# A change to a kernel

A Trainium2 kernel in raw Bass. Each change is traced through the code before it is run; then its result is given, and at the end why.

## The inputs

The reference program's inputs, by name, type and shape:

~~~text
L0_attn_x: float32 [4, 1024, 128]
L0_attn_ln1_w: float32 [128]
L0_attn_ln1_b: float32 [128]
L0_attn_ln2_w: float32 [128]
L0_attn_ln2_b: float32 [128]
L0_attn_time_decay: float32 [128]
L0_attn_time_first: float32 [128]
L0_attn_tmk: float32 [128]
L0_attn_tmv: float32 [128]
L0_attn_tmr: float32 [128]
L0_attn_att_kw: float32 [128, 128]
L0_attn_att_vw: float32 [128, 128]
L0_attn_att_rw: float32 [128, 128]
L0_attn_att_ow: float32 [128, 128]
L0_attn_f_tmk: float32 [128]
L0_attn_f_tmr: float32 [128]
L0_attn_f_kw: float32 [512, 128]
L0_attn_f_rw: float32 [128, 128]
L0_attn_f_vw: float32 [128, 512]
L0_ffn_Wr: float32 [8, 128]
L0_ffn_W1: float32 [8, 512, 128]
L0_ffn_b1: float32 [8, 512]
L0_ffn_W2: float32 [8, 128, 512]
L0_ffn_b2: float32 [8, 128]
~~~

## The kernel

This version passes the check below. Parts that the changes do not touch are left out, as marked.

~~~python
import numpy as np
import concourse.bass as bass
from concourse import mybir
from contextlib import ExitStack
P = 128
BATCH, TIME, CH = 4, 1024, 128
TOK = 512
NT = TOK // P
CHUNKS = BATCH * TIME // TOK
PAIR = TIME // TOK
EXP = 8
HID = 512
HC = HID // P
EPS = 1e-5
NEG_BIG = -1e38
MASKED = -3e38
(LN1_W, LN1_B, LN2_W, LN2_B, DECAY, FIRST, TMK, TMV, TMR, F_TMK, F_TMR) = range(11)
VECTORS = 11
PROJ = ("k", "v", "r", "o", "fr")
PAIRS = HC // 2
CUT = 3
SPLIT = (("PV", "PV"), ("PV", "PV"), ("PV", "PV"), ("PV", "AP"),
         ("AV", "AP"), ("AV", "AP"), ("AV", "AP"), ("AV", "AP"))
def pair_count(rounds, takes, e=EXP, j=0):
    flat = [how for pairs in SPLIT for how in pairs][:e * PAIRS + j]
    return sum(rounds in (None, r) and takes in (None, t) for r, t in flat)
EVENTS = dict(
    up_done=EXP * HC, y_done=EXP, k_ps=1, v_ps=1, r_ps=1, xnT_ps=1, zT_ps=1, router_ps=1, logit_ps=1, wT_ps=1,
    o_ps=1, h2T_ps=1, fr_ps=1, fk_ps=HC, fv_ps=1, fin_ps=1,
    gelu_done=EXP * HC, k_sb=1, v_sb=1, h1_ready=1, logitT_sb=1, exp_done=1, rt_ready=1, ed_ready=1, wT_sb=1,
    h2_ready=1, th_ready=1, x_hi_ready=1, act_hi=pair_count("A", None), relu_done=HC, kk_ready=HC,
    y_taken=EXP, xsplit=1, dve_lo=pair_count(None, "V"), stat1=1, norm1=1, mix1=1, args_ready=1, logit_sb=1, ed_arg=1, w_ready=1,
    rw_ready=1, bb_ready=1, x1_ready=1, stat2=1, norm2=1, mix2=1, fin_ready=1, out_ready=1,
    moe_added=EXP - 1, rstd1=1, rstd2=1, n2_ready=1, den_ready=1, xs_ready=1,
    pool_hi=pair_count("P", None), pool_lo=pair_count(None, "P"),
    x_loaded=16, w_stored=16, w_spread_a=16, w_spread_b=16, out_stored=16,
)
AHEAD = dict(
    tensor=("fin_ps", "fk_ps", "fv_ps", "o_ps"), vector=("fin_ready", "mix2", "out_ready"),
    gpsimd=("moe_added",), sync=("out_stored",),
)
def build(nc, x, vec, projs, fk, fv, wr, w1, b1, w2, b2, out):
    f32, f32r = mybir.dt.float32, mybir.dt.float32r
    ALU, ACT, AX = mybir.AluOpType, mybir.ActivationFunctionType, mybir.AxisListType
    ctx = ExitStack()
    with ctx:
        def sb(name, shape, dt=f32):
            return ctx.enter_context(nc.sbuf_tensor(name, shape, dt))
        def sem(name):
            return ctx.enter_context(nc.semaphore(name))
# ... lines 51 to 57 left out
        w1_hi, w1_lo = sb("w1_hi", [P, EXP, HID], f32r), sb("w1_lo", [P, EXP, HID], f32r)
        w2_hi, w2_lo = sb("w2_hi", [P, EXP, HID], f32r), sb("w2_lo", [P, EXP, HID], f32r)
# ... lines 60 to 63 left out
        neg_half, euler = sb("neg_half", [P, NT]), sb("euler", [P, NT])
        x_tok = [sb(f"x_tok{i}", [P, NT, CH]) for i in range(2)]
        xn_tok = [sb(f"xn_tok{i}", [P, NT, CH]) for i in range(2)]
        z_tok = sb("z_tok", [P, NT, CH])
        x1_tok = sb("x1_tok", [P, NT, CH])
        z2_tok = z_tok
        xs_tok = sb("xs_tok", [P, NT, CH])
        bn1, bn2 = sb("bn1", [P, NT, 6]), sb("bn2", [P, NT, 6])
        mv1, mv2 = sb("mv1", [P, NT, 2]), sb("mv2", [P, NT, 2])
        ve1, ve2 = sb("ve1", [P, NT]), sb("ve2", [P, NT])
        ra, rb, rz = sb("ra", [P, NT]), sb("rb", [P, NT]), sb("rz", [P, NT])
# ... lines 75 to 88 left out
        w_bc = sb("w_bc", [P, EXP, TOK])
# ... lines 90 to 92 left out
        h2 = [sb(f"h2_{i}", [P, 1 + TOK]) for i in range(2)]
# ... lines 94 to 98 left out
        ex = sb("ex", [P, 4, TOK])
# ... lines 100 to 109 left out
        def bank(name):
            return ctx.enter_context(nc.psum_tensor(name, [P, TOK], f32))
        H = [bank(f"ps_h{i}") for i in range(3)]
        Y = bank("ps_y")
        A = [bank(f"ps_a{i}") for i in range(4)]
        FK_BANKS = (2, 3, 1, 2)
        w_dram = nc.dram_tensor("w_scratch", [CHUNKS, EXP, TOK], f32, kind="Internal").ap()
        x_t = x.rearrange("(q n p) c -> q p n c", n=NT, p=P)
        out_t = out.rearrange("(q n p) c -> q p n c", n=NT, p=P)
        S = {name: sem(name) for name in EVENTS}
        vec_in, wr_in, late_in = sem("vec_in"), sem("wr_in"), sem("late_in")
        const_ready, dve_const, negw_ready = sem("const_ready"), sem("dve_const"), sem("negw_ready")
        wr_rounded, wr_split = sem("wr_rounded"), sem("wr_split")
        UNITS = 2 * EXP
        unit_in = [sem(f"unit_in{u}") for u in range(UNITS)]
        roundings, logit_turns = sem("roundings"), sem("logit_turns")
        unit_rounded, unit_split = sem("unit_rounded"), sem("unit_split")
        def unit_raw(u):
            return ex[:, u % 12, :] if u % 12 < 4 else w_bc[:, u - 4, :]
        def unit_part(u, w1_part, w2_part):
            return (w2_part if u % 2 else w1_part)[:, u // 2, :]
        dve_step, pool_step, act_step = sem("dve_step"), sem("pool_step"), sem("act_step")
        def until_hi(eng, b, off, e, j):
            by = SPLIT[e][j][0]
            until(eng, {"A": "act_hi", "P": "pool_hi"}[by], b, off, pair_count(by, None, e, j) + 1)
        def until_lo(eng, b, off, e, j):
            by = SPLIT[e][j][1]
            until(eng, {"V": "dve_lo", "P": "pool_lo"}[by], b, off, pair_count(None, by, e, j) + 1)
        def until(eng, name, b, off, k):
            n = EVENTS[name]
            least = n * off + k
            ahead = n if any(name in names for names in AHEAD.values()) else 0
            if isinstance(b, int):
                if PAIR * n * b + least > 0:
                    eng.wait_ge(S[name], PAIR * n * b + least + ahead)
            else:
                assert least + ahead > 0, (name, off, k)
                eng.wait_ge(S[name], b * (PAIR * n) + (least + ahead))
        def signal_ahead(eng, which):
            for name in AHEAD[which]:
                eng.sem_inc(S[name], EVENTS[name])
        half_step = [0]
        def steps(eng, own):
            count = [0]
            def step(ins):
                count[0] += 1
                ins.then_inc(own, 1)
                return count[0]
            def after(n):
                if n:
                    eng.wait_ge(own, n)
            def restart():
                if count[0]:
                    eng.wait_ge(own, count[0])
                    eng.sem_clear(own)
                    count[0] = 0
                    half_step[0] = 0
            return step, after, restart
        def schedule(eng, slot, restart=None):
            for e in range(CUT):
                slot(0, 0, e)
            if restart:
                restart()
            with eng.Fori(0, CHUNKS // PAIR - 1) as b:
                for off, es in ((0, range(CUT, EXP)), (1, range(EXP)), (2, range(CUT))):
                    for e in es:
                        slot(b, off, e)
                if restart:
                    restart()
            last = CHUNKS // PAIR - 1
            for off, es in ((0, range(CUT, EXP)), (1, range(EXP))):
                for e in es:
                    slot(last, off, e)
        def has(b, off):
            return not isinstance(b, int) or 0 <= PAIR * b + off < CHUNKS
        def bcast(t):
            return t[:].rearrange("p (n o) -> p n o", o=1).to_broadcast([P, NT, EXP])
        block = ctx.enter_context(nc.Block())
        @block.sync
        def _(sp):
            signal_ahead(sp, "sync")
            sp.dma_start(x_tok[0][:], x_t[0]).then_inc(S["x_loaded"], 16)
            sp.dma_start(vec_sb[:], vec).then_inc(vec_in, 16)
            sp.dma_start(wr_sb[:], wr).then_inc(wr_in, 16)
            def load_unit(u):
                sp.dma_start(unit_raw(u), unit_part(u, w1, w2)).then_inc(unit_in[u], 16)
            def spread(q, half):
                name = ("w_spread_a", "w_spread_b")[half]
                until(sp, "y_taken", 0, q - 1, EXP // 2 * (half + 1))
                es = slice(half * EXP // 2, (half + 1) * EXP // 2)
                sp.dma_start(w_bc[:, es, :], w_dram[q:q + 1, es, :].to_broadcast([P, EXP // 2, TOK]))\
                  .then_inc(S[name], 16)
            def keep_w(q):
                until(sp, "wT_sb", 0, q, 1)
                sp.dma_start(w_dram[q], wT[:]).then_inc(S["w_stored"], 16)
                until(sp, "w_stored", 0, q, 16)
            def load(q):
                until(sp, "xs_ready", 0, q - 2, 1)
                until(sp, "x_loaded", 0, q - 1, 16)
                sp.dma_start(x_tok[q % 2][:], x_t[q]).then_inc(S["x_loaded"], 16)
            def store(q):
                until(sp, "out_ready", 0, q, 1)
                sp.dma_start(out_t[q], xs_tok[:]).then_inc(S["out_stored"], 16)
            for u in range(2):
                load_unit(u)
            sp.dma_start(b1_sb[:], b1).then_inc(vec_in, 16)
            sp.dma_start(b2_sb[:], b2).then_inc(vec_in, 16)
            for u in range(2, 8):
                load_unit(u)
            load(1)
            for u in range(8, 12):
                load_unit(u)
            for u in range(12, UNITS):
                sp.wait_ge(unit_split, u - 12 + 1)
                load_unit(u)
            keep_w(0)
            sp.wait_ge(unit_split, 8)
            spread(0, 0)
            sp.wait_ge(unit_split, 12)
            spread(0, 1)
            for q in range(CHUNKS):
                if q > 0:
                    store(q - 1)
                if q + 1 < CHUNKS:
                    if q + 2 < CHUNKS:
                        load(q + 2)
                    keep_w(q + 1)
                    spread(q + 1, 0)
                    spread(q + 1, 1)
            store(CHUNKS - 1)
            until(sp, "out_stored", 0, CHUNKS - 1, 16)
        @block.tensor
        def _(pe):
            def split_mm(dst, w_h, w_l, a_h, a_l):
                nc.tensor.matmul(dst, w_h, a_h, start=True, stop=False)
                nc.tensor.matmul(dst, w_h, a_l, start=False, stop=False)
                return nc.tensor.matmul(dst, w_l, a_h, start=False, stop=True)
            def up(b, off, e):
                for m in range(HC):
                    i = HC * e + m
                    if i == 0:
                        until(pe, "xsplit", b, off, 1)
                    if i >= 3:
                        until(pe, "gelu_done", b, off, i - 2)
                    else:
                        until(pe, "gelu_done", b, off - 1, (31, 32, 30)[i])
                    cols = slice(m * P, (m + 1) * P)
                    split_mm(H[i % 3][:], w1_hi[:, e, cols], w1_lo[:, e, cols], x_hi[off % 2][:],
                             x_lo[off % 2][:]).then_inc(S["up_done"], 1)
            def down(b, off, e):
                until(pe, "y_taken", b, off, e)
                for m in range(HC):
                    if m % 2 == 0:
                        until_lo(pe, b, off, e, m // 2)
                    w_h, w_l = (t[:, e, m * P:(m + 1) * P] for t in (w2_hi, w2_lo))
                    nc.tensor.matmul(Y[:], w_h, g_hi[:, e % 2, m, :], start=(m == 0), stop=False)
                    nc.tensor.matmul(Y[:], w_h, g_lo[:, e % 2, m, :], start=False, stop=False)
                    last = nc.tensor.matmul(Y[:], w_l, g_hi[:, e % 2, m, :], start=False, stop=(m == HC - 1))
                last.then_inc(S["y_done"], 1)
            def turn(dst, src, name):
                for n in range(NT):
                    last = nc.tensor.transpose(dst[:, n * P:(n + 1) * P], src(n), ident[:])
                last.then_inc(S[name], 1)
            def front(b, off):
                until(pe, "norm1", b, off, 1)
                until(pe, "relu_done", b, off - 2, HC)
                turn(A[2], lambda n: xn_tok[off % 2][:, n, :], "xnT_ps")
                turn(A[3], lambda n: z_tok[:, n, :], "zT_ps")
            def router(b, off):
                until(pe, "xsplit", b, off, 1)
                until(pe, "out_ready", b, off - 2, 1)
                split_mm(A[1][0:EXP, :], wr_hi[:], wr_lo[:], x_hi[off % 2][:], x_lo[off % 2][:])\
                    .then_inc(S["router_ps"], 1)
            def turn_logits(b, off):
                until(pe, "logitT_sb", b, off, 1)
                pe.sem_inc(logit_turns, 1)
                for n in range(NT):
                    last = nc.tensor.transpose(A[1][:, n * EXP:(n + 1) * EXP], logitT[:, n * P:(n + 1) * P],
                                               ident[0:EXP, 0:EXP])
                last.then_inc(S["logit_ps"], 1)
            def turn_w(b, off):
                until(pe, "w_ready", b, off, 1)
                for n in range(NT):
                    last = nc.tensor.transpose(A[1][0:EXP, n * P:(n + 1) * P], w_tok[:, n, :], ident[:])
                last.then_inc(S["wT_ps"], 1)
            def channel_out(b, off):
                until(pe, *(("v_sb", b, off + 1, 1) if has(b, off + 1) else ("relu_done", b, off, HC - 1)))
                for j in range(HC):
                    until(pe, "kk_ready", b, off, j + 1)
                    last = nc.tensor.matmul(A[1][:], fv_sb[:, j, :], kk[:, j, :], start=(j == 0), stop=(j == HC - 1))
                last.then_inc(S["fv_ps"], 1)
            def finish_turn(b, off):
                until(pe, "fin_ready", b, off, 1)
                turn(A[1], lambda n: fin[:, n * P:(n + 1) * P], "fin_ps")
            def slot(b, off, e):
                first = isinstance(b, int) and PAIR * b + off == 0
                if first:
                    pe.wait_ge(unit_split, 2 * (e + 1) + 1)
                if e + 1 < EXP:
                    up(b, off, e + 1)
                elif has(b, off + 1):
                    up(b, off + 1, 0)
                if e == 0:
                    if first:
                        pe.wait_ge(late_in, 16 * 3)
                    until(pe, "mix1", b, off, 1)
                    until(pe, "th_ready", b, off - 1, 1)
                    nc.tensor.matmul(A[0][:], proj_sb[:, 0, :], xk[:], start=True, stop=True).then_inc(S["k_ps"], 1)
                    until(pe, "relu_done", b, off - 1, HC - 1)
                    nc.tensor.matmul(A[1][:], proj_sb[:, 1, :], xv[:], start=True, stop=True).then_inc(S["v_ps"], 1)
                if e == 2 and not first:
                    finish_turn(b, off - 1)
                if e == 4 and has(b, off + 1):
                    router(b, off + 1)
                if e == 6:
                    until(pe, "norm2", b, off, 1)
                    until(pe, *(("h1_ready", b, off + 1, 1) if has(b, off + 1)
                                else ("relu_done", b, off - 1, HC)))
                    turn(A[3], lambda n: z2_tok[:, n, :], "h2T_ps")
                if e == 7:
                    if has(b, off + 1):
                        turn_w(b, off + 1)
                    until(pe, "mix2", b, off, 1)
                    until(pe, "x1_ready", b, off, 1)
                    nc.tensor.matmul(A[0][:], proj_sb[:, 4, :], xr2[:], start=True, stop=True).then_inc(S["fr_ps"], 1)
                    for j in range(HC):
                        if j == 0:
                            until(pe, *(("xsplit", b, off + 1, 1) if has(b, off + 1)
                                        else ("relu_done", b, off - 1, HC)))
                        if j == 1:
                            until(pe, "h2_ready", b, off, 1)
                        if j == 2:
                            until(pe, *(("wT_sb", b, off + 1, 1) if has(b, off + 1)
                                        else ("out_ready", b, off - 1, 1)))
                        if j == 3:
                            until(pe, "relu_done", b, off, 1)
                        nc.tensor.matmul(A[FK_BANKS[j]][:], fk_sb[:, j * P:(j + 1) * P], xk2[:],
                                         start=True, stop=True).then_inc(S["fk_ps"], 1)
                if first:
                    pe.wait_ge(unit_split, 2 * e + 2)
                down(b, off, e)
                if e == 0 and not first:
                    channel_out(b, off - 1)
                if e == 1:
                    until(pe, "k_sb", b, off, 1)
                    nc.tensor.matmul(A[0][:], proj_sb[:, 2, :], xr[:], start=True, stop=True).then_inc(S["r_ps"], 1)
                    if has(b, off + 1):
                        front(b, off + 1)
                if e == 4:
# ... lines 359 to 363 left out
                                                start=True, stop=True)
                    last.then_inc(S["o_ps"], 1)
                if first and e == CUT - 1:
                    pe.wait_ge(unit_split, UNITS)
            signal_ahead(pe, "tensor")
            pe.wait_ge(const_ready, 2)
            front(0, 0)
            pe.wait_ge(wr_split, 1)
            router(0, 0)
            pe.wait_ge(unit_split, 1)
            up(0, 0, 0)
            turn_logits(0, 0)
            turn_w(0, 0)
            schedule(pe, slot)
            last = CHUNKS // PAIR - 1
            channel_out(last, 1)
            finish_turn(last, 1)
        @block.scalar
        def _(act):
            act.dma_start(proj_sb[:], projs).then_inc(late_in, 16)
            act.dma_start(fk_sb[:], fk).then_inc(late_in, 16)
            act.dma_start(fv_sb[:], fv).then_inc(late_in, 16)
            def gelu(b, off, e):
                def round_pair(j):
                    until(act, "gelu_done", b, off, HC * e + 2 * j + 2)
                    until(act, "y_done", b, off, e - 1)
                    nc.scalar.activation(g_hi[:, e % 2, 2 * j:2 * j + 2, :], g_raw[:, 2 * j:2 * j + 2, :], ACT.Copy)\
                      .then_inc(S["act_hi"], 1)
                for m in range(HC):
                    i = HC * e + m
                    if m % 2 == 0:
                        until_lo(act, b, off if e else off - 1, (e - 1) % EXP, m // 2)
                    until(act, "up_done", b, off, i + 1)
                    nc.scalar.activation(g_raw[:, m, :], H[i % 3][:], ACT.Gelu,
                                         bias=b1_sb[:, e, m:m + 1]).then_inc(S["gelu_done"], 1)
                    if m == 2 and SPLIT[e][0][0] == "A":
                        round_pair(0)
                if SPLIT[e][1][0] == "A":
                    round_pair(1)
            def scaled(b, off, h, src, w_col, b_col, name, freed):
                until(act, freed, b, off - 1, 1)
                if off % 2 == 1:
                    until(act, name, b, off - 1, 1)
                    nc.scalar.activation(h[1][:, 0:1], h[0][:, TOK:TOK + 1], ACT.Copy)
                nc.scalar.activation(h[off % 2][:, 1:1 + TOK], src, ACT.Identity, bias=vec_sb[:, b_col:b_col + 1],
                                     scale=vec_sb[:, w_col:w_col + 1]).then_inc(S[name], 1)
            def front(b, off):
                until(act, "xnT_ps", b, off, 1)
                until(act, "up_done", b, off - 2, EXP * HC)
                nc.scalar.activation(x_hi[off % 2][:], A[2][:], ACT.Copy).then_inc(S["x_hi_ready"], 1)
                until(act, "zT_ps", b, off, 1)
                scaled(b, off, h1, A[3][:], LN1_W, LN1_B, "h1_ready", "mix1")
            def take_logits(b, off):
                until(act, "router_ps", b, off, 1)
                until(act, "w_stored", b, off - 1, 16)
                nc.scalar.activation(logitT[:], A[1][0:EXP, :], ACT.Copy).then_inc(S["logitT_sb"], 1)
            def take_w(b, off):
                until(act, "wT_ps", b, off, 1)
                nc.scalar.activation(wT[:], A[1][0:EXP, :], ACT.Copy).then_inc(S["wT_sb"], 1)
            def slot(b, off, e):
                if e + 1 < EXP:
                    gelu(b, off, e + 1)
                elif has(b, off + 1):
                    gelu(b, off + 1, 0)
                if e == 0:
                    until(act, "k_ps", b, off, 1)
                    until(act, "rw_ready", b, off - 1, 1)
                    nc.scalar.activation(kT[:], A[0][:], ACT.Copy).then_inc(S["k_sb"], 1)
                    until(act, "v_ps", b, off, 1)
                    nc.scalar.activation(vT[:], A[1][:], ACT.Copy).then_inc(S["v_sb"], 1)
                if e == 1:
                    until(act, "args_ready", b, off, 1)
                    nc.scalar.activation(ex[:], ex[:], ACT.Exp).then_inc(S["exp_done"], 1)
                if e == 2:
                    until(act, "r_ps", b, off, 1)
                    until(act, "args_ready", b, off, 1)
                    nc.scalar.activation(rt[:], A[0][:], ACT.Tanh, scale=0.5).then_inc(S["rt_ready"], 1)
                    if has(b, off + 1):
                        front(b, off + 1)
                if e == 4 and has(b, off + 1):
                    take_logits(b, off + 1)
                if e == 6:
                    until(act, "h2T_ps", b, off, 1)
                    scaled(b, off, h2, A[3][:], LN2_W, LN2_B, "h2_ready", "mix2")
                if e == 7:
                    if has(b, off + 1):
                        take_w(b, off + 1)
                    until(act, "fr_ps", b, off, 1)
                    nc.scalar.activation(th[:], A[0][:], ACT.Tanh, scale=0.5).then_inc(S["th_ready"], 1)
                    until(act, "fv_ps", b, off - 1, 1)
                    for j in range(HC + 1):
                        if j < HC:
                            until(act, "fk_ps", b, off, j + 1)
                            nc.scalar.activation(kk[:, j, :], A[FK_BANKS[j]][:], ACT.Relu)\
                              .then_inc(S["relu_done"], 1)
                        if j > 0:
                            until(act, "relu_done", b, off, j)
                            nc.scalar.activation(kk[:, j - 1, :], kk[:, j - 1, :], ACT.Square)\
                              .then_inc(S["kk_ready"], 1)
            act.wait_ge(vec_in, 16 * 3)
            nc.scalar.activation(negw[:], vec_sb[:, DECAY:DECAY + 1], ACT.Exp).then_inc(act_step, 1)
            act.wait_ge(act_step, 1)
            nc.scalar.activation(negw[:], negw[:], ACT.Copy, scale=-1.0).then_inc(negw_ready, 1)
            act.wait_ge(dve_const, 2)
            front(0, 0)
            take_logits(0, 0)
            gelu(0, 0, 0)
            take_w(0, 0)
            schedule(act, slot)
        @block.vector
        def _(dve):
            V = nc.vector
            step, after, restart = steps(dve, dve_step)
            def stats(src, bn, mv, ve, name):
                for n in range(NT):
                    t = step(V.bn_stats(bn[:, n, :], src[:, n, :]))
                for n in range(NT):
                    after(t - NT + 1 + n)
                    u = step(V.bn_aggr(mv[:, n, :], bn[:, n, :]))
                after(u)
                V.tensor_scalar(ve[:].rearrange("p (n o) -> p n o", o=1), mv[:, :, 1:2], EPS, None, ALU.add)\
                 .then_inc(S[name], 1)
            def normalize(dst, src, mv, r):
                for n in range(NT):
                    last = V.tensor_scalar(dst[:, n, :], src[:, n, :], mv[:, n, 0:1], r[:, n:n + 1],
                                           ALU.subtract, ALU.mult)
                return last
            def front_stats(b, off):
                until(dve, "x_loaded", b, off, 16)
                stats(x_tok[off % 2], bn1, mv1, ve1, "stat1")
            def front_norm(b, off):
                until(dve, "rstd1", b, off, 1)
                until(dve, "h2T_ps", b, off - 2, 1)
                until(dve, "zT_ps", b, off - 1, 1)
                normalize(xn_tok[off % 2], x_tok[off % 2], mv1, ra)
                normalize(z_tok, x_tok[off % 2], mv1, rz).then_inc(S["norm1"], 1)
            def split_x(b, off):
                until(dve, "x_hi_ready", b, off, 1)
                V.tensor_tensor(x_lo[off % 2][:], A[2][:], x_hi[off % 2][:].bitcast(f32), ALU.subtract)\
                 .then_inc(S["xsplit"], 1)
            def split_g(b, off, e, j):
                if SPLIT[e][j][1] != "V":
                    return
                until_hi(dve, b, off, e, j)
                part = slice(2 * j, 2 * j + 2)
                V.tensor_tensor(g_lo[:, e % 2, part, :], g_raw[:, part, :], g_hi[:, e % 2, part, :].bitcast(f32),
                                ALU.subtract).then_inc(S["dve_lo"], 1)
            def mixes(h, diff, outs, name):
                now, before = h[:, 1:1 + TOK], h[:, 0:TOK]
                after(step(V.tensor_tensor(diff[:], now, before, ALU.subtract)))
                for dst, mu in outs:
                    last = V.scalar_tensor_tensor(out=dst[:], in0=diff[:], scalar=vec_sb[:, mu:mu + 1], in1=before,
                                                  op0=ALU.mult, op1=ALU.add)
                last.then_inc(S[name], 1)
            def mix1(b, off):
                until(dve, "h1_ready", b, off, 1)
                until(dve, "r_ps", b, off - 1, 1)
                until(dve, "mix2", b, off - 1, 1)
                mixes(h1[off % 2], dif, ((xk, TMK), (xv, TMV), (xr, TMR)), "mix1")
            def first_best(src, peak, same, tie_, f, pick):
                after(step(V.tensor_reduce(out=peak[:], in_=src[:], op=ALU.max, axis=AX.X)))
                after(step(V.tensor_tensor(same[:], src[:], bcast(peak), ALU.is_equal)))
                after(step(V.tensor_tensor(tie_[:], same[:], rank[:].rearrange("p (o e) -> p o e", o=1)
                                           .to_broadcast([P, NT, EXP]), ALU.mult)))
                after(step(V.tensor_reduce(out=f[:], in_=tie_[:], op=ALU.max, axis=AX.X)))
                after(step(V.tensor_tensor(pick[:], tie_[:], bcast(f), ALU.is_equal)))
            def choose(b, off):
                until(dve, "logit_ps", b, off, 1)
                V.tensor_copy(lg[:].rearrange("p n e -> p (n e)"), A[1][:, 0:NT * EXP]).then_inc(S["logit_sb"], 1)
                until(dve, "logit_sb", b, off, 1)
                first_best(lg, m1, eq, tie, f1, pick1)
                after(step(V.scalar_tensor_tensor(out=lg2[:], in0=pick1[:], scalar=MASKED, in1=lg[:],
                                                  op0=ALU.mult, op1=ALU.add)))
            def choose_second(b, off):
                first_best(lg2, m2, eq2, tie2, f2, pick2)
                V.tensor_tensor(gap[:], m2[:], m1[:], ALU.subtract).then_inc(S["ed_arg"], 1)
            def weigh(b, off):
                until(dve, "ed_ready", b, off, 1)
                after(step(V.tensor_scalar(dn[:], ed[:], 1.0, None, ALU.add)))
                after(step(V.reciprocal(g1[:], dn[:])))
                t = step(V.tensor_tensor(g2[:], ed[:], g1[:], ALU.mult))
                u = step(V.tensor_tensor(wa[:], pick1[:], bcast(g1), ALU.mult))
                after(t)
                v = step(V.tensor_tensor(wb[:], pick2[:], bcast(g2), ALU.mult))
                after(v)
                until(dve, "wT_ps", b, off - 1, 1)
                V.tensor_tensor(w_tok[:], wa[:], wb[:], ALU.add).then_inc(S["w_ready"], 1)
            def state_max(b, off):
                until(dve, "k_sb", b, off, 1)
                until(dve, "rw_ready", b, off - 1, 1)
                for t, start in ((pp, NEG_BIG), (aa, 0.0), (bb, 0.0)):
                    s = step(V.tensor_copy(t[:, 0:1], t[:, TOK:TOK + 1]) if off % 2 else V.memset(t[:, 0:1], start))
                after(s)
                half_step[0] = step(V.tensor_tensor_scan(
                    pp[:, 1:1 + TOK], negw[:, 0:1].to_broadcast([P, TOK]), kT[:], pp[:, 0:1], ALU.add, ALU.max))
            def state_args(b, off):
# ... lines 560 to 570 left out
                V.scalar_tensor_tensor(out=ex[:, E2, :], in0=kT[:], scalar=u, in1=pm[:],
                                       op0=ALU.add, op1=ALU.subtract).then_inc(S["args_ready"], 1)
            def scan_weights(b, off):
                until(dve, "exp_done", b, off, 1)
                until(dve, "v_sb", b, off, 1)
                until(dve, "fr_ps", b, off - 1, 1)
                V.tensor_tensor_scan(bb[:, 1:1 + TOK], ex[:, E1B, :], ex[:, E2B, :], bb[:, 0:1],
                                     ALU.mult, ALU.add).then_inc(S["bb_ready"], 1)
                half_step[0] = step(V.tensor_tensor(e2v[:], ex[:, E2B, :], vT[:], ALU.mult))
            def scan_values(b, off):
                after(half_step[0])
                after(step(V.tensor_tensor_scan(aa[:, 1:1 + TOK], ex[:, E1B, :], e2v[:], aa[:, 0:1],
                                                ALU.mult, ALU.add)))
                until(dve, "fin_ps", b, off - 1, 1)
                half_step[0] = step(V.tensor_tensor(num[:], ex[:, E1, :], aa[:, 0:TOK], ALU.mult))
            HALVES = (slice(0, TOK // 2), slice(TOK // 2, TOK))
# ... lines 587 to 593 left out
            def receptance_half(b, off):
                until(dve, "den_ready", b, off, 1)
                step(V.reciprocal(den[:, HALVES[0]], den[:, HALVES[0]]))
            def receptance_rest(b, off):
                t = step(V.reciprocal(den[:, HALVES[1]], den[:, HALVES[1]]))
                after(t)
                V.scalar_tensor_tensor(out=rw[:], in0=num[:], scalar=0.5, in1=den[:], op0=ALU.mult, op1=ALU.mult)\
                 .then_inc(S["rw_ready"], 1)
            def take_y(b, off, e):
# ... lines 603 to 612 left out
                V.scalar_tensor_tensor(out=dst, in0=Y[:], scalar=b2_sb[:, e:e + 1], in1=w_bc[:, e, :],
                                       op0=ALU.add, op1=ALU.mult).then_inc(S["y_taken"], 1)
            def finish_gate(b, off):
                until(dve, "fv_ps", b, off, 1)
# ... lines 617 to 621 left out
                V.scalar_tensor_tensor(out=fin[:], in0=gated[:], scalar=0.5, in1=moe[:, off % 2, :],
                                       op0=ALU.mult, op1=ALU.add).then_inc(S["fin_ready"], 1)
            def finish_out(b, off):
                until(dve, "fin_ps", b, off, 1)
                until(dve, "xs_ready", b, off, 1)
                V.tensor_tensor(xs_tok[:].rearrange("p n c -> p (n c)"), A[1][:],
                                xs_tok[:].rearrange("p n c -> p (n c)"), ALU.add).then_inc(S["out_ready"], 1)
            def slot(b, off, e):
                first = isinstance(b, int) and PAIR * b + off == 0
                ahead = has(b, off + 1)
                nxt = (b, off, e + 1) if e + 1 < EXP else (b, off + 1, 0) if ahead else None
                if e == 0 and ahead:
                    front_stats(b, off + 1)
                if e == 1:
                    state_args(b, off)
                if e == 3 and ahead:
                    split_x(b, off + 1)
                if e == 4:
                    receptance_rest(b, off)
                if e == 5:
                    until(dve, "o_ps", b, off, 1)
                    V.tensor_tensor(x1_tok[:].rearrange("p n c -> p (n c)"), A[0][:],
                                    xn_tok[off % 2][:].rearrange("p n c -> p (n c)"), ALU.add).then_inc(S["x1_ready"], 1)
                    until(dve, "x1_ready", b, off, 1)
                    stats(x1_tok, bn2, mv2, ve2, "stat2")
                if e == 7 and ahead:
                    mix1(b, off + 1)
                if nxt:
                    split_g(*nxt, 0)
                if e == 2 and not first:
                    finish_out(b, off - 1)
                if e == 3:
                    receptance(b, off)
                if e == 6 and ahead:
                    weigh(b, off + 1)
                if nxt:
                    split_g(*nxt, 1)
                if e == 0:
                    state_max(b, off)
                    if ahead:
                        front_norm(b, off + 1)
                if e == 1 and not first:
                    finish_gate(b, off - 1)
                if e == 2:
                    scan_weights(b, off)
                    scan_values(b, off)
                if e == 3:
                    receptance_half(b, off)
                if e == 4 and ahead:
                    choose(b, off + 1)
                    choose_second(b, off + 1)
                if e == 5:
                    until(dve, "rstd2", b, off, 1)
                    if ahead:
                        until(dve, "zT_ps", b, off + 1, 1)
                    normalize(z2_tok, x1_tok, mv2, r2).then_inc(S["norm2"], 1)
                if e == 6:
                    until(dve, "h2_ready", b, off, 1)
                    until(dve, "mix1", b, off, 1)
                    mixes(h2[off % 2], dif, ((xr2, F_TMR), (xk2, F_TMK)), "mix2")
                take_y(b, off, e)
            def split_unit(u):
                dve.wait_ge(unit_rounded, u + 1)
                V.tensor_tensor(unit_part(u, w1_lo, w2_lo), unit_raw(u), unit_part(u, w1_hi, w2_hi).bitcast(f32),
                                ALU.subtract).then_inc(unit_split, 1)
            signal_ahead(dve, "vector")
            for t in (h1[0], h2[0]):
                V.memset(t[:, 0:1], 0.0).then_inc(dve_const, 1)
            front_stats(0, 0)
            dve.wait_ge(wr_rounded, 1)
            V.tensor_tensor(wr_lo[:], wr_sb[:], wr_hi[:].bitcast(f32), ALU.subtract).then_inc(wr_split, 1)
            front_norm(0, 0)
            split_unit(0)
            split_x(0, 0)
            split_unit(1)
            choose(0, 0)
            choose_second(0, 0)
            split_unit(2)
            split_unit(3)
            weigh(0, 0)
            split_g(0, 0, 0, 0)
            split_g(0, 0, 0, 1)
            for u in range(4, 8):
                split_unit(u)
            mix1(0, 0)
            for u in range(8, 12):
                split_unit(u)
            for u in range(12, UNITS):
                split_unit(u)
            dve.wait_ge(negw_ready, 1)
            schedule(dve, slot, restart)
            last = CHUNKS // PAIR - 1
            finish_gate(last, 1)
            finish_out(last, 1)
        @block.gpsimd
        def _(pool):
            G = nc.gpsimd
            step, after, restart = steps(pool, pool_step)
            def add_y(b, off, e):
                until(pool, "y_taken", b, off, e + 1)
                if e > 1:
                    until(pool, "moe_added", b, off, e - 1)
                acc = moe[:, off % 2, :]
                G.tensor_tensor(acc, acc, y_w[:, e % 2, :], ALU.add)\
                 .then_inc(S["moe_added"], 1)
            def roots1(b, off):
                until(pool, "stat1", b, off, 1)
                until(pool, "norm1", b, off - 1, 1)
                var = mv1[:, :, 1:2].rearrange("p n o -> p (n o)")
                after(step(G.tensor_tensor(ra[:], ve1[:], neg_half[:], ALU.pow)))
                after(step(G.tensor_tensor(rb[:], ra[:], ra[:], ALU.mult)))
                after(step(G.tensor_tensor(rb[:], rb[:], var, ALU.mult)))
                after(step(G.tensor_scalar(rb[:], rb[:], EPS, None, ALU.add)))
                after(step(G.tensor_tensor(rb[:], rb[:], neg_half[:], ALU.pow)))
                G.tensor_tensor(rz[:], ra[:], rb[:], ALU.mult).then_inc(S["rstd1"], 1)
            def round_g(b, off, e, j):
                part = slice(2 * j, 2 * j + 2)
                if SPLIT[e][j][0] == "P":
                    until(pool, "gelu_done", b, off, HC * e + 2 * j + 2)
                    until(pool, "y_done", b, off, e - 1)
                    pool.sem_inc(roundings, 1)
                    G.tensor_scalar(g_hi[:, e % 2, part, :], g_raw[:, part, :], 1.0, 0.0, ALU.mult, ALU.add)\
                     .then_inc(S["pool_hi"], 1)
                if SPLIT[e][j][1] == "P":
                    until_hi(pool, b, off, e, j)
                    G.tensor_tensor(g_lo[:, e % 2, part, :], g_raw[:, part, :], g_hi[:, e % 2, part, :].bitcast(f32),
                                    ALU.subtract).then_inc(S["pool_lo"], 1)
            def exp_gap(b, off):
                until(pool, "ed_arg", b, off, 1)
                G.tensor_tensor(ed[:], euler[:], gap[:], ALU.pow).then_inc(S["ed_ready"], 1)
            def slot(b, off, e):
                nxt = (b, off, e + 1) if e + 1 < EXP else (b, off + 1, 0) if has(b, off + 1) else None
                if e == 2:
                    until(pool, "exp_done", b, off, 1)
                    until(pool, "v_sb", b, off, 1)
                    until(pool, "fin_ready", b, off - 1, 1)
                    G.tensor_tensor(n2[:], ex[:, E2, :], vT[:], ALU.mult).then_inc(S["n2_ready"], 1)
                if e == 6 and has(b, off + 1):
                    exp_gap(b, off + 1)
                if nxt:
                    round_g(*nxt, 0)
                if e == 3:
                    until(pool, "bb_ready", b, off, 1)
                    after(step(G.tensor_tensor(den[:], ex[:, E1, :], bb[:, 0:TOK], ALU.mult)))
                    G.tensor_tensor(den[:], den[:], ex[:, E2, :], ALU.add).then_inc(S["den_ready"], 1)
                elif e >= 2:
                    if e == 5:
                        until(pool, "stat2", b, off, 1)
                        G.tensor_tensor(r2[:], ve2[:], neg_half[:], ALU.pow).then_inc(S["rstd2"], 1)
                    add_y(b, off, e - 1)
                elif e == 0 and not (isinstance(b, int) and PAIR * b + off == 0):
                    add_y(b, off - 1, EXP - 1)
                if nxt:
                    round_g(*nxt, 1)
                if e == 3:
                    add_y(b, off, e - 1)
                if e == 0 and has(b, off + 1):
                    roots1(b, off + 1)
                if e == 5:
                    until(pool, "out_stored", b, off - 1, 16)
                    G.tensor_tensor(xs_tok[:], x_tok[off % 2][:], x1_tok[:], ALU.add).then_inc(S["xs_ready"], 1)
            signal_ahead(pool, "gpsimd")
            step(G.memset(neg_half[:], -0.5))
            step(G.memset(euler[:], float(np.e)))
            step(G.memset(ident[:], 0.0))
            after(step(G.memset(rank[:], 0.0)))
            G.affine_select(out=ident[:], in_=ident[:], compare_op=ALU.not_equal, fill=1.0, base=0,
                            pattern=[[-1, P]], channel_multiplier=1).then_inc(const_ready, 1)
            for e in range(EXP):
                last = G.memset(rank[:, e:e + 1], float(EXP - e))
            last.then_inc(const_ready, 1)
            pool.wait_ge(wr_in, 16)
            G.tensor_scalar(wr_hi[:], wr_sb[:], 1.0, 0.0, ALU.mult, ALU.add).then_inc(wr_rounded, 1)
            roots1(0, 0)
            for u in range(UNITS):
                if u == 4:
                    exp_gap(0, 0)
                    round_g(0, 0, 0, 0)
                    round_g(0, 0, 0, 1)
                pool.wait_ge(unit_in[u], 16)
                G.tensor_scalar(unit_part(u, w1_hi, w2_hi), unit_raw(u), 1.0, 0.0, ALU.mult, ALU.add)\
                 .then_inc(unit_rounded, 1)
            schedule(pool, slot, restart)
            add_y(CHUNKS // PAIR - 1, 1, EXP - 1)
def kernel(L0_attn_x, L0_attn_ln1_w, L0_attn_ln1_b, L0_attn_ln2_w, L0_attn_ln2_b, L0_attn_time_decay,
           L0_attn_time_first, L0_attn_tmk, L0_attn_tmv, L0_attn_tmr, L0_attn_att_kw, L0_attn_att_vw,
           L0_attn_att_rw, L0_attn_att_ow, L0_attn_f_tmk, L0_attn_f_tmr, L0_attn_f_kw, L0_attn_f_rw,
           L0_attn_f_vw, L0_ffn_Wr, L0_ffn_W1, L0_ffn_b1, L0_ffn_W2, L0_ffn_b2):
    import concourse.bacc as bacc
    from concourse.bass_utils import run_bass_kernel_spmd
    def lay(a):
        return np.ascontiguousarray(a)
    a = np.asarray
    arrays = dict(
        x=lay(a(L0_attn_x).reshape(BATCH * TIME, CH)),
        vec=lay(np.stack([a(v) for v in (
            L0_attn_ln1_w, L0_attn_ln1_b, L0_attn_ln2_w, L0_attn_ln2_b, L0_attn_time_decay, L0_attn_time_first,
            L0_attn_tmk, L0_attn_tmv, L0_attn_tmr, L0_attn_f_tmk, L0_attn_f_tmr)], axis=1)),
        projs=lay(np.stack([a(w).T for w in (
            L0_attn_att_kw, L0_attn_att_vw, L0_attn_att_rw, L0_attn_att_ow, L0_attn_f_rw)], axis=1)),
        fk=lay(a(L0_attn_f_kw).T),
        fv=lay(a(L0_attn_f_vw).T.reshape(HC, P, CH).transpose(1, 0, 2)),
        wr=lay(a(L0_ffn_Wr).T),
        w1=lay(a(L0_ffn_W1).transpose(2, 0, 1)),
        b1=lay(a(L0_ffn_b1).reshape(EXP, HC, P).transpose(2, 0, 1)),
        w2=lay(a(L0_ffn_W2).transpose(0, 2, 1).reshape(EXP, HC, P, CH).transpose(2, 0, 1, 3).reshape(P, EXP, HID)),
        b2=lay(a(L0_ffn_b2).T),
    )
    nc = bacc.Bacc("TRN2", target_bir_lowering=False, num_devices=1)
    args = [nc.dram_tensor(n, v.shape, mybir.dt.from_np(v.dtype), kind="ExternalInput").ap() for n, v in arrays.items()]
    out = nc.dram_tensor("out", (BATCH * TIME, CH), mybir.dt.float32, kind="ExternalOutput").ap()
    build(nc, *args, out)
    r = run_bass_kernel_spmd(nc, [arrays], core_ids=[0])
    return r.results[0]["out"].reshape(BATCH, TIME, CH)
~~~

## The check

Each version is built for the chip and then run in the instruction-level simulator with its race detector on. The run must end, and the outputs must be finite and agree with the reference within bounds. A version can fail by a data race, a semaphore race, a deadlock, NaN or inf, wrong values, a read of memory that it has not written, or a refusal by the build. The simulator fills memory that was never written with NaN and refuses most reads of bytes that still belong to an earlier tile. The race detector takes semaphore waits and drains, with what follows from them, as order. Queue order serves between TensorE's matmuls and transposes, except in the row-tile case below; on another engine it does not order a compute instruction's write after an earlier compute instruction's read, whatever the distance. It also counts as data races, when nothing orders them, two engines on one PSUM bank and 32-partition quadrant, reads included; two matmuls from different row tiles of one tiling mode into one bank and quadrant; and two Pool instructions in which different Q7 cores both read or both write the same 16 partitions, the cores being counted from each operand's start partition. A wait on an engine's compute instruction covers its earlier compute instructions. Most reads of SBUF or PSUM bytes last written under another tensor's name are refused, padding included.

## Change 1, to the kernel above

~~~diff
--- before.py
+++ after.py
@@ -29,9 +29,9 @@
     o_ps=1, h2T_ps=1, fr_ps=1, fk_ps=HC, fv_ps=1, fin_ps=1,
     gelu_done=EXP * HC, k_sb=1, v_sb=1, h1_ready=1, logitT_sb=1, exp_done=1, rt_ready=1, ed_ready=1, wT_sb=1,
     h2_ready=1, th_ready=1, x_hi_ready=1, act_hi=pair_count("A", None), relu_done=HC, kk_ready=HC,
-    y_taken=EXP, xsplit=1, dve_lo=pair_count(None, "V"), stat1=1, norm1=1, mix1=1, args_ready=1, logit_sb=1, ed_arg=1, w_ready=1,
+    y_taken=EXP, xsplit=1, dve_lo=pair_count(None, "V"), stat1=1, norm_x=1, norm1=1, mix1=1, args_ready=1, logit_sb=1, ed_arg=1, w_ready=1,
     rw_ready=1, bb_ready=1, x1_ready=1, stat2=1, norm2=1, mix2=1, fin_ready=1, out_ready=1,
-    moe_added=EXP - 1, rstd1=1, rstd2=1, n2_ready=1, den_ready=1, xs_ready=1,
+    moe_added=EXP - 1, rstd_x=1, rstd1=1, rstd2=1, n2_ready=1, den_ready=1, xs_ready=1,
     pool_hi=pair_count("P", None), pool_lo=pair_count(None, "P"),
     x_loaded=16, w_stored=16, w_spread_a=16, w_spread_b=16, out_stored=16,
 )
@@ -124,10 +124,21 @@
         unit_in = [sem(f"unit_in{u}") for u in range(UNITS)]
         roundings, logit_turns = sem("roundings"), sem("logit_turns")
         unit_rounded, unit_split = sem("unit_rounded"), sem("unit_split")
+        UNIT_PLACES = (x1_tok[:].rearrange("p n c -> p (n c)"), xs_tok[:].rearrange("p n c -> p (n c)"),
+                       h2[0][:, 1:1 + TOK], h2[1][:, 1:1 + TOK])
+        UNITS_FIRST, UNITS_SLOT = 4, 4
         def unit_raw(u):
-            return ex[:, u % 12, :] if u % 12 < 4 else w_bc[:, u - 4, :]
+            if u < 4:
+                return ex[:, u, :]
+            if 8 <= u < 12:
+                return w_bc[:, u - 4, :]
+            return UNIT_PLACES[u % 4]
         def unit_part(u, w1_part, w2_part):
-            return (w2_part if u % 2 else w1_part)[:, u // 2, :]
+            if u == UNITS - 1:
+                return w2_part[:, EXP - 1, :]
+            return w1_part[:, (u + 1) // 2, :] if u % 2 or u == 0 else w2_part[:, u // 2 - 1, :]
+        def units_until(e):
+            return 2 * e if e else 1
         dve_step, pool_step, act_step = sem("dve_step"), sem("pool_step"), sem("act_step")
         def until_hi(eng, b, off, e, j):
             by = SPLIT[e][j][0]
@@ -214,17 +225,16 @@
                 load_unit(u)
             sp.dma_start(b1_sb[:], b1).then_inc(vec_in, 16)
             sp.dma_start(b2_sb[:], b2).then_inc(vec_in, 16)
-            for u in range(2, 8):
+            for u in range(2, 4):
                 load_unit(u)
             load(1)
-            for u in range(8, 12):
-                load_unit(u)
-            for u in range(12, UNITS):
-                sp.wait_ge(unit_split, u - 12 + 1)
+            for u in range(4, 12):
                 load_unit(u)
             keep_w(0)
-            sp.wait_ge(unit_split, 8)
             spread(0, 0)
+            for u in range(12, UNITS):
+                sp.wait_ge(unit_split, u - 8 + 1)
+                load_unit(u)
             sp.wait_ge(unit_split, 12)
             spread(0, 1)
             for q in range(CHUNKS):
@@ -271,9 +281,10 @@
                     last = nc.tensor.transpose(dst[:, n * P:(n + 1) * P], src(n), ident[:])
                 last.then_inc(S[name], 1)
             def front(b, off):
-                until(pe, "norm1", b, off, 1)
+                until(pe, "norm_x", b, off, 1)
                 until(pe, "relu_done", b, off - 2, HC)
                 turn(A[2], lambda n: xn_tok[off % 2][:, n, :], "xnT_ps")
+                until(pe, "norm1", b, off, 1)
                 turn(A[3], lambda n: z_tok[:, n, :], "zT_ps")
             def router(b, off):
                 until(pe, "xsplit", b, off, 1)
@@ -304,13 +315,14 @@
             def slot(b, off, e):
                 first = isinstance(b, int) and PAIR * b + off == 0
                 if first:
-                    pe.wait_ge(unit_split, 2 * (e + 1) + 1)
+                    pe.wait_ge(unit_split, units_until(e + 1))
                 if e + 1 < EXP:
                     up(b, off, e + 1)
                 elif has(b, off + 1):
                     up(b, off + 1, 0)
                 if e == 0:
                     if first:
+                        turn_w(b, off)
                         pe.wait_ge(late_in, 16 * 3)
                     until(pe, "mix1", b, off, 1)
                     until(pe, "th_ready", b, off - 1, 1)
@@ -346,7 +358,7 @@
                         nc.tensor.matmul(A[FK_BANKS[j]][:], fk_sb[:, j * P:(j + 1) * P], xk2[:],
                                          start=True, stop=True).then_inc(S["fk_ps"], 1)
                 if first:
-                    pe.wait_ge(unit_split, 2 * e + 2)
+                    pe.wait_ge(unit_split, units_until(e + 1) + 1)
                 down(b, off, e)
                 if e == 0 and not first:
                     channel_out(b, off - 1)
@@ -370,10 +382,9 @@
             front(0, 0)
             pe.wait_ge(wr_split, 1)
             router(0, 0)
-            pe.wait_ge(unit_split, 1)
+            pe.wait_ge(unit_split, units_until(0))
             up(0, 0, 0)
             turn_logits(0, 0)
-            turn_w(0, 0)
             schedule(pe, slot)
             last = CHUNKS // PAIR - 1
             channel_out(last, 1)
@@ -426,6 +437,8 @@
                 elif has(b, off + 1):
                     gelu(b, off + 1, 0)
                 if e == 0:
+                    if isinstance(b, int) and PAIR * b + off == 0:
+                        take_w(b, off)
                     until(act, "k_ps", b, off, 1)
                     until(act, "rw_ready", b, off - 1, 1)
                     nc.scalar.activation(kT[:], A[0][:], ACT.Copy).then_inc(S["k_sb"], 1)
@@ -468,7 +481,6 @@
             front(0, 0)
             take_logits(0, 0)
             gelu(0, 0, 0)
-            take_w(0, 0)
             schedule(act, slot)
         @block.vector
         def _(dve):
@@ -492,10 +504,11 @@
                 until(dve, "x_loaded", b, off, 16)
                 stats(x_tok[off % 2], bn1, mv1, ve1, "stat1")
             def front_norm(b, off):
+                until(dve, "rstd_x", b, off, 1)
+                normalize(xn_tok[off % 2], x_tok[off % 2], mv1, ra).then_inc(S["norm_x"], 1)
                 until(dve, "rstd1", b, off, 1)
                 until(dve, "h2T_ps", b, off - 2, 1)
                 until(dve, "zT_ps", b, off - 1, 1)
-                normalize(xn_tok[off % 2], x_tok[off % 2], mv1, ra)
                 normalize(z_tok, x_tok[off % 2], mv1, rz).then_inc(S["norm1"], 1)
             def split_x(b, off):
                 until(dve, "x_hi_ready", b, off, 1)
@@ -656,6 +669,9 @@
                     weigh(b, off + 1)
                 if nxt:
                     split_g(*nxt, 1)
+                if first and e < CUT:
+                    for u in range(UNITS_FIRST + UNITS_SLOT * e, UNITS_FIRST + UNITS_SLOT * (e + 1)):
+                        split_unit(u)
                 if e == 0:
                     state_max(b, off)
                     if ahead:
@@ -694,19 +710,14 @@
             split_unit(0)
             split_x(0, 0)
             split_unit(1)
+            split_unit(2)
             choose(0, 0)
             choose_second(0, 0)
-            split_unit(2)
-            split_unit(3)
-            weigh(0, 0)
             split_g(0, 0, 0, 0)
             split_g(0, 0, 0, 1)
-            for u in range(4, 8):
-                split_unit(u)
+            weigh(0, 0)
             mix1(0, 0)
-            for u in range(8, 12):
-                split_unit(u)
-            for u in range(12, UNITS):
+            for u in range(3, UNITS_FIRST):
                 split_unit(u)
             dve.wait_ge(negw_ready, 1)
             schedule(dve, slot, restart)
@@ -728,7 +739,8 @@
                 until(pool, "stat1", b, off, 1)
                 until(pool, "norm1", b, off - 1, 1)
                 var = mv1[:, :, 1:2].rearrange("p n o -> p (n o)")
-                after(step(G.tensor_tensor(ra[:], ve1[:], neg_half[:], ALU.pow)))
+                G.tensor_tensor(ra[:], ve1[:], neg_half[:], ALU.pow).then_inc(S["rstd_x"], 1)
+                until(pool, "rstd_x", b, off, 1)
                 after(step(G.tensor_tensor(rb[:], ra[:], ra[:], ALU.mult)))
                 after(step(G.tensor_tensor(rb[:], rb[:], var, ALU.mult)))
                 after(step(G.tensor_scalar(rb[:], rb[:], EPS, None, ALU.add)))
@@ -746,6 +758,10 @@
                     until_hi(pool, b, off, e, j)
                     G.tensor_tensor(g_lo[:, e % 2, part, :], g_raw[:, part, :], g_hi[:, e % 2, part, :].bitcast(f32),
                                     ALU.subtract).then_inc(S["pool_lo"], 1)
+            def round_unit(u):
+                pool.wait_ge(unit_in[u], 16)
+                G.tensor_scalar(unit_part(u, w1_hi, w2_hi), unit_raw(u), 1.0, 0.0, ALU.mult, ALU.add)\
+                 .then_inc(unit_rounded, 1)
             def exp_gap(b, off):
                 until(pool, "ed_arg", b, off, 1)
                 G.tensor_tensor(ed[:], euler[:], gap[:], ALU.pow).then_inc(S["ed_ready"], 1)
@@ -773,6 +789,9 @@
                     add_y(b, off - 1, EXP - 1)
                 if nxt:
                     round_g(*nxt, 1)
+                if e < CUT and isinstance(b, int) and PAIR * b + off == 0:
+                    for u in range(UNITS_FIRST + UNITS_SLOT * e, UNITS_FIRST + UNITS_SLOT * (e + 1)):
+                        round_unit(u)
                 if e == 3:
                     add_y(b, off, e - 1)
                 if e == 0 and has(b, off + 1):
@@ -793,14 +812,11 @@
             pool.wait_ge(wr_in, 16)
             G.tensor_scalar(wr_hi[:], wr_sb[:], 1.0, 0.0, ALU.mult, ALU.add).then_inc(wr_rounded, 1)
             roots1(0, 0)
-            for u in range(UNITS):
-                if u == 4:
-                    exp_gap(0, 0)
-                    round_g(0, 0, 0, 0)
-                    round_g(0, 0, 0, 1)
-                pool.wait_ge(unit_in[u], 16)
-                G.tensor_scalar(unit_part(u, w1_hi, w2_hi), unit_raw(u), 1.0, 0.0, ALU.mult, ALU.add)\
-                 .then_inc(unit_rounded, 1)
+            for u in range(UNITS_FIRST):
+                round_unit(u)
+            round_g(0, 0, 0, 0)
+            round_g(0, 0, 0, 1)
+            exp_gap(0, 0)
             schedule(pool, slot, restart)
             add_y(CHUNKS // PAIR - 1, 1, EXP - 1)
 def kernel(L0_attn_x, L0_attn_ln1_w, L0_attn_ln1_b, L0_attn_ln2_w, L0_attn_ln2_b, L0_attn_time_decay,
~~~

### Trace

1. The diff in order.
   - EVENTS gains `norm_x` and `rstd_x` (two semaphores).
   - `UNIT_PLACES` names x1_tok, xs_tok, h2[0] and h2[1]. `unit_raw`, `unit_part` and `units_until` remap the 16 weight units.
   - sync reorders the loads: 4..11 have no wait, keep_w(0) and spread(0,0) come next, and 12..15 wait for `unit_split`.
   - PE `front` waits norm_x for xn and norm1 for z. In the first chunk the slot waits use `units_until`. `turn_w(0,0)` moves from before the schedule into slot 0, after up(0,0,1). The wait before up(0,0,0) is still 1.
   - ACT `take_w(0,0)` moves from before the schedule into slot 0, after gelu(0,0,1).
   - DVE `front_norm` normalizes xn first. Units 4..15 are split in slots 0, 1 and 2, and `weigh` follows split_g.
   - Pool `roots1` signals rstd_x. Units 4..15 are rounded in slots 0..2, and exp_gap follows round_g.

2. Unit mapping. u=0 is w1[0], u=1 is w1[1], u=2 is w2[0], u=3 is w1[2], u=4 is w2[1], u=13 is w1[7], u=14 is w2[6] and u=15 is w2[7]. Every expert half appears once. `units_until(e)` gives 1, 2, 4, 6, and w1[e] is unit 2e-1 for e>0, so 2e splits suffice. w2[e] is unit 2e+2 and needs 2e+3, which is `units_until(e + 1) + 1`. The first slots wait 2/3, 4/5 and 6/7, and slot 2 then waits 16. The counts agree.

3. Do the staging places collide? Units 0..3 use ex, 4..7 use x1_tok, xs_tok, h2[0][1:513] and h2[1][1:513], 8..11 use w_bc[4..7], and 12..15 reuse the four places of 4..7. Unit 12 is loaded after `unit_split` 5 and unit 15 after 8, so each old user has been split, and rounded before that. spread(0,0) writes w_bc[0..3], which no unit uses now. spread(0,1) waits 12. The memsets of h2 touch only column 0.

4. Is the first real write of those places ordered after the DVE and Pool reads? DVE writes x1_tok at e=5 after `until(dve, "o_ps", ...)`. PE issued that matmul after `pe.wait_ge(unit_split, UNITS)`, which covers the splits, and each split waited `unit_rounded`. Pool writes xs_tok after `stat2`, which follows the same chain. ACT writes h2[0] after h2T_ps, again past the wait for 16. For ex, unit 3 is read before slot 0, and `after(s)` in state_max covers that read before state_args. That function is partly left out, but its printed write to ex comes in slot 1. All are ordered.

5. front_norm. Can the early write of xn_tok hit a reader? PE's transpose of chunk off-2 is covered because split_x of that chunk waited x_hi_ready, which follows xnT_ps. The x1 add that reads xn_tok of that chunk is followed by a wait on x1_ready. ra is written before rstd_x, and its next write waits norm1 of the previous chunk, which follows both normalizes. On A[2], norm_x comes later on DVE than split_x of the previous chunk, and relu_done is still waited. A[3] is still behind norm1. These hold.

6. Deadlock check of the prologue. Pool: rounds 0..3, round_g for expert 0 (gelu_done 2 and 4), exp_gap (ed_arg). DVE: splits 0..2, choose (logit_ps), then split_g (pool_hi 1 and 2), then weigh (ed_ready). pool_hi needs nothing from DVE beyond xsplit and split 1. logit_ps needs up(0,0,0), which needs gelu_done 1 and unit_split 1. In slot 0, PE needs unit_split 2, then w_ready, then mix1. DVE sends both before the schedule. DVE splits 4..7 need Pool's rounds, which follow gelu_done of expert 1. Only up(0,0,1) is needed there. take_y(0) (partly left out) presumably needs spread(0,0), which needs wT_sb from ACT's slot 0. No cycle shows.

7. The moved turn_w and take_w. They share bank A[1] with the logits and the v projection. The moved PE code runs:
   `turn_w(b, off)`, `pe.wait_ge(late_in, 16 * 3)`, `until(pe, "mix1", b, off, 1)`, `until(pe, "th_ready", b, off - 1, 1)`, the k matmul into A[0], `until(pe, "relu_done", b, off - 1, HC - 1)`, then the v matmul into `A[1][:]`.
   ACT reads the transposed weights with `nc.scalar.activation(wT[:], A[1][0:EXP, :], ACT.Copy)`. What keeps the v matmul behind that read?

8. Each wait, with numbers for b=0, off=0:
   - late_in ≥ 48: three loads, unrelated to take_w.
   - mix1 ≥ 1: signalled by DVE's mix1(0,0), which waits h1_ready 1 and the pre-signalled mix2. h1_ready comes from ACT's front(0,0), long before take_w. DVE's weigh and split_g before it need nothing from take_w either.
   - th_ready: least is 1·(-1)+1 = 0, so no wait is issued.
   - relu_done: least is 4·(-1)+3 = -1, so no wait is issued.
   - up(0,0,1) waits gelu_done up to i-2 = 5 at i=7, but that stands before turn_w.

9. Did something close this before the change? ACT then issued take_w(0,0) between gelu(0,0,0) and gelu(0,0,1). gelu_done 5 is the first activation of gelu(0,0,1), so PE's wait for 5 in up(0,0,1) covered take_w, and the v matmul came after it. Now ACT's order is gelu(0,0,1) and then take_w. gelu_done 5..8 all precede take_w, so that cover has gone.

10. Is the overlap only theoretical? take_w waits wT_ps 1, which fires on completion of turn_w's last transpose. PE goes on to the k matmul and the v matmul with nothing from ACT in between. The v matmul writes all 128 partitions of A[1] and ACT reads partitions 0..7: the same bank, quadrant 0, and the same bytes. The Trainium skill's PSUM page says two engines on one bank and quadrant at once raise a collision, and needs a semaphore there. ACT could also copy v's values into wT. In the steady state the next A[1] matmul waits `wT_sb` at j == 2; slot 0 has no such wait.

11. Weighing. The unit staging, norm_x/rstd_x and semaphore counts hold, and no cycle was found. The unordered pair is ACT's read of A[1][0:8] in take_w(0,0) and PE's v matmul into A[1]. It is missing on every schedule and is met in slot 0, before any output exists. The forecast is a data race on PSUM bank A[1], ahead of any wrong values it might cause.

Verdict before the run: it fails with a data race (chance of passing: 4 in 100).

### Result

The version failed with a data race.

~~~text
PsumBankConflict: PSUM bank conflict (core 0): PE WRITE(ps_a1) and the earlier Activation READ(ps_a1) both use PSUM bank 5, partitions 0-31, and nothing orders them: the earlier instruction is Activation instruction #17 and engine PE is only synchronized with Activation instructions through #13.
Prior Instruction I-1756 : ACT Activation wait:S[wT_ps]>=1 out=[dt.float32@wT_set:[[512, 8], [1, 512]]] in=[dt.float32@ps_a1_set:[[512, 8], [1, 512]], 0, 1, 0] func=ActivationFunctionType.Copy  update:S[wT_sb]++1
Current Instruction I-238 :  PE Matmult out=[dt.float32@ps_a1_set:[[512, 128], [1, 512]]] in=[dt.float32@xv_set:[[512, 128], [1, 512]], dt.float32@proj_sb_set+128:[[640, 128], [1, 128]]] start_tensor_calc=True stop_tensor_calc=True tile_size=(128, 128) tile_position=(0, 0)  update:S[v_ps]++1
~~~

## Trying a fix

Steps 7 to 10 found this pair. Activation instruction #17 is `take_w(0,0)` reading `ps_a1`, bank 5, partitions 0-31; PE's v matmul, I-238, knows Activation only through #13, the `gelu_done` 5 wait. PE must wait for `wT_sb` before that matmul.

~~~diff
--- before.py
+++ after.py
@@ -328,4 +328,6 @@
                     until(pe, "th_ready", b, off - 1, 1)
                     nc.tensor.matmul(A[0][:], proj_sb[:, 0, :], xk[:], start=True, stop=True).then_inc(S["k_ps"], 1)
+                    if first:
+                        until(pe, "wT_sb", b, off, 1)
                     until(pe, "relu_done", b, off - 1, HC - 1)
                     nc.tensor.matmul(A[1][:], proj_sb[:, 1, :], xv[:], start=True, stop=True).then_inc(S["v_ps"], 1)
~~~

The patched wait asks for `wT_sb` 1, which Activation sends when its read of bank A[1] completes, so the v matmul follows it. The added risk is a cycle, but `take_w` needs only `turn_w` and expert 1's gelus, whose PE work is issued before the wait. Later chunks already wait for `wT_sb` in slot 7. A second fault hidden behind the first, in the moved weight units or the left-out lines, remains possible but none shows. Chance of passing: 91 in 100.

The patched version passed the check.

The run confirms that the `wT_sb` wait cures the race without removing the move; it was not run on a chip. The v matmul can no longer overlap the copy. The same wait right after `turn_w(b, off)` would also serve, but would hold the k matmul too. The forecast's argument against a cycle leaves out what those two need in turn: `turn_w` waits for `w_ready`, and expert 1's gelus wait for `dve_lo` 1 and 2. DVE sends all of these in its prologue, which does not wait for `take_w`.

## Why change 1 failed

The deciding rule is that two engines on one bank and quadrant need an order between them; it comes from the check. Before the change `take_w(0, 0)` stood ahead of `gelu(0,0,1)`, whose first activation `up` waits for at i=7, so that wait covered the copy. The Trainium skill's PSUM page reports such overlaps as a hardware error with wrong reads. An overlapping run on a chip would be harmed (not run).

The trace in hindsight. The forecast was right. Steps 8 to 10 decided it: step 8 found no wait that covers the copy, step 9 found the lost cover, and step 10 named the pair.

Step 2 is false in "w2[e] is unit 2e+2" as a general rule: for e=7 that gives 16, while `unit_part` puts `w2[7]` at `UNITS - 1`, which is 15. The step's own list has it right, and no first-chunk wait uses the formula there, since `first` holds only in slots 0 to `CUT - 1`; the wait for `UNITS` comes at `CUT - 1`.

Step 6 is false in "Only up(0,0,1) is needed there": expert 1's gelus also wait for `dve_lo` 1 and 2, which DVE sends before the schedule, so no cycle follows. Step 8 is false in saying that `mix1(0,0)` waits for the pre-signalled `mix2`: there least is 1·(-1)+1 = 0, so `until` issues no wait. Neither slip changes the verdict.

Step 6 rests partly on a guess about `take_y`, and step 4 leaned on the partly unseen `state_args`. The pass of the patched version shows no race or deadlock there in the simulator, though it does not show the left-out lines.

To carry over. When a PSUM copy is moved later in its engine's stream, list the waits of the other engine that covered it only by counting a later instruction there, and check that the next writer of that bank and quadrant is still ordered after the copy.
